# A change to a kernel

A Trainium2 kernel in raw Bass. Each change is traced through the code before it is run; then its result is given, and at the end why.

## The inputs

The reference program's inputs, by name, type and shape:

~~~text
L0_attn_x: float32 [2, 2048, 256]
L0_attn_ln1_g: float32 [256]
L0_attn_ln1_b: float32 [256]
L0_attn_in_proj_w: float32 [256, 1024]
L0_attn_conv_w: float32 [512, 1, 4]
L0_attn_conv_b: float32 [512]
L0_attn_x_proj_w: float32 [512, 48]
L0_attn_dt_proj_w: float32 [16, 512]
L0_attn_dt_proj_b: float32 [512]
L0_attn_A_log: float32 [512, 16]
L0_attn_D: float32 [512]
L0_attn_out_proj_w: float32 [512, 256]
L0_attn_ln2_g: float32 [256]
L0_attn_ln2_b: float32 [256]
L0_attn_ffn_w1: float32 [256, 1024]
L0_attn_ffn_b1: float32 [1024]
L0_attn_ffn_w2: float32 [1024, 256]
L0_attn_ffn_b2: float32 [256]
L0_ffn_w_gate: float32 [704, 256]
L0_ffn_w_up: float32 [704, 256]
L0_ffn_w_down: float32 [256, 704]
L1_attn_in_proj_weight: float32 [768, 256]
L1_attn_in_proj_bias: float32 [768]
L1_attn_out_proj_weight: float32 [256, 256]
L1_attn_out_proj_bias: float32 [256]
L1_ffn_qweights: int32 [6, 256, 256]
L1_ffn_scales: float32 [6, 256, 16]
L1_ffn_biases: float32 [6, 256]
L1_ffn_lora_a: float32 [6, 32, 256]
L1_ffn_lora_b: float32 [6, 256, 32]
L1_ffn_ln_gamma: float32 [3, 256]
L1_ffn_ln_beta: float32 [3, 256]
~~~

## The kernel

This version passes the check below. Parts that the changes do not touch are left out, as marked.

~~~python
from contextlib import ExitStack
import numpy as np
import concourse.bass as bass
from concourse import mybir
from concourse.alu_op_type import AluOpType as ALU
F32 = mybir.dt.float32
F32R = mybir.dt.float32r
I32 = mybir.dt.int32
ACT = mybir.ActivationFunctionType
AX = mybir.AxisListType
P = 128
B, L, D = 2, 2048, 256
TC = 128
NC = L // TC
TOK = B * TC
DI, NS, RK, NTAP = 512, 16, 16, 4
DG = DI // P
KD = D // P
FF = 1024
FG = FF // P
IQ = 704
IH = IQ // 2
IK = -(-IQ // P)
IL = IQ - (IK - 1) * P
QB = 16
GR = 88
NGP = IQ // GR
NH, HD = 16, 16
QKV = 3 * D
NLIN, LR = 6, 32
NROW = NLIN // 2
EPS = 1e-5
SEG = TC + 1
XW = NTAP - 1 + TC
MAGIC = 1.5 * 2 ** 22
NUDGE = float(1 - 2.0 ** -24)
USES = {
# ... lines 38 to 47 left out
OWN = {"A": -1, "B": -1, "C": -2, "M": 0, "F": 1}
NBANK = 3
NSPREAD = 3
PE_SLOT = {
# ... lines 52 to 68 left out
PERIODS = range(-1, NC + 2)
def there(chunk):
    return 0 <= chunk < NC
def place_of(group, name):
    names = [n for n, _ in USES[group]]
    at = names.index(name)
    who = USES[group][at][1]
    return at + 1, who, sum(w == who for _, w in USES[group][:at + 1])
def count(group, who=None):
    return sum(who is None or w == who for _, w in USES[group])
ORDER = [(_c + OWN[_g], _g, _n) for _c in PERIODS for _s in range(NS) for _g, _n in PE_SLOT.get(_s, [])
         if there(_c + OWN[_g])]
BANK = {_key: _k % NBANK for _k, _key in enumerate(ORDER)}
EARLIER = {_key: ORDER[_k - NBANK] for _k, _key in enumerate(ORDER) if _k >= NBANK}
PER = dict(
    f_stats=4, f_small=10, f_norm=4, u_saved=1, xp_split=1,
    sp_act=2, sp_pool=2, dtw_ready=3, conv_done=3 * DG, xc_ready=2,
    s_bias=1, h_bias=3,
    bc_spread=NS, bc_sbuf=NS, decay_ready=NS, drive_ready=2 * NS, scan_done=NS, hc_done=NS,
    carry_saved=NS, y_summed=NS + 1,
    yg_ready=2, quant_dve=24, quant_pool=6, s0_ready=1, x1_ready=1,
    op_stats=5, x1_stats=5, b0_stats=5, b1_stats=5, b2_stats=5,
    op_rstd=1, x1_rstd=1, b0_rstd=1, b1_rstd=1, b2_rstd=1, xht_ready=1, h_ready=1,
    kv_diff=2, attn_dve=12, attn_exp=2, gate_ready=1, final_ready=2, stored=16,
    x_loaded=16, x_again=16,
)
for _g in USES:
    PER["pe_" + _g] = count(_g)
    PER["act_" + _g] = count(_g, "act")
    PER["dve_" + _g] = count(_g, "dve")
def value(chunk, name, k):
    return (chunk + 1) * PER[name] + k
def program(nc, x, ln1_g, ln1_b, in_proj_w, conv_w, conv_b, x_proj_w, dt_proj_w, dt_proj_b, A_log, Dskip,
# ... lines 102 to 104 left out
    with ctx:
        def sb(name, shape, dt=F32, stack=ctx):
            return stack.enter_context(nc.sbuf_tensor(name, shape, dt))
        def sem(name):
            return ctx.enter_context(nc.semaphore(name))
# ... lines 110 to 126 left out
        b_l = sb("b_l", [P, 3, D])
        cw = sb("cw", [P, DG, NTAP])
        cb = sb("cb", [P, DG])
        dtb = sb("dtb", [P, DG])
        dsk = sb("dsk", [P, DG])
        bf1 = sb("bf1", [P, FG])
        g1c, b1c = sb("g1c", [P, KD]), sb("b1c", [P, KD])
        g2c, b2c = sb("g2c", [P, KD]), sb("b2c", [P, KD])
        lgc, lbc = sb("lgc", [P, 3, KD]), sb("lbc", [P, 3, KD])
        aneg = sb("aneg", [P, DG, NS])
        ident = sb("ident", [P, P])
        pick = sb("pick", [64, 2 * NS], F32R)
        mhalf, epsc, mone = (sb(n, [P, 2]) for n in ("mhalf", "epsc", "mone"))
        zero8 = sb("zero8", [P, DG * B])
        y_ps = [ctx.enter_context(nc.psum_tensor(f"y_ps{j}", [P, DI], F32)) for j in range(2)]
        bc_ps = [ctx.enter_context(nc.psum_tensor(f"bc_ps{k}", [P, 2, TOK], F32)) for k in range(NSPREAD)]
        bank = [ctx.enter_context(nc.psum_tensor(f"bank{k}", [P, 512], F32)) for k in range(NBANK)]
        S = {name: sem(name) for name in PER}
        c_load, c_done, c_prep, c_pe, c_ev, c_pool = (
            sem(n) for n in ("const_loaded", "const_ready", "prep_dve", "prep_pe", "prep_evac", "prep_pool"))
        p_act = sem("prep_act")
        def fp4_dve_scale(v, src, rows, nb, amax, scl, rcp, done, wait):
            v.tensor_reduce(out=amax, in_=src, op=ALU.max, axis=AX.X, apply_absolute_value=True).then_inc(*done)
            wait()
            v.tensor_scalar(scl, amax, 1.0 / 6.0, 1e-12, ALU.mult, ALU.max).then_inc(*done)
            wait()
            v.reciprocal(rcp, scl).then_inc(*done)
            wait()
            v.tensor_scalar(rcp, rcp, NUDGE, None, ALU.mult).then_inc(*done)
        with ExitStack() as pre:
            gate_raw = sb("gate_raw", [GR, 2, NGP, D], F32, pre)
# ... lines 158 to 230 left out
            with nc.Block() as block:
                @block.sync
                def _(sp):
                    with nc.allow_non_contiguous_dma(reason="vectors laid one element a partition, once"):
                        for dst, src in loads:
                            sp.dma_start(dst, src).then_inc(c_load, 16)
                @block.gpsimd
                def _(pool):
                    nc.gpsimd.memset(ident[:, :], 0.0).then_inc(c_done, 1)
                    nc.gpsimd.memset(mhalf[:, :], -0.5).then_inc(c_done, 1)
                    nc.gpsimd.memset(epsc[:, :], EPS).then_inc(c_done, 1)
                    nc.gpsimd.memset(mone[:, :], -1.0).then_inc(c_done, 1)
                    nc.gpsimd.memset(zero8[:, :], 0.0).then_inc(c_done, 1)
                    pool.wait_ge(c_done, 5)
                    nc.gpsimd.affine_select(out=ident[:, :], in_=ident[:, :], compare_op=ALU.not_equal, fill=1.0,
                                            base=0, pattern=[[-1, P]], channel_multiplier=1).then_inc(c_done, 1)
                    for name in PER:
                        pool.sem_inc(S[name], PER[name])
                    pool.wait_ge(c_load, 16 * n_loads)
                    for n, (src, rows, nb) in enumerate(quants):
                        pool.wait_ge(c_prep, 6 * n + 4)
                        nc.gpsimd.tensor_tensor(src, src, q_rcp[0:rows, 0:nb, None].to_broadcast([rows, nb, QB]),
                                                ALU.mult).then_inc(c_pool, 1)
                        pool.wait_ge(c_ev2, 2 * n + 2)
                        nc.gpsimd.tensor_tensor(src, src, q_scl[0:rows, 0:nb, None].to_broadcast([rows, nb, QB]),
                                                ALU.mult).then_inc(c_pool, 1)
                @block.vector
                def _(dve):
                    v = nc.vector
                    dve.wait_ge(c_load, 16 * n_loads)
                    n_prep = [0]
                    def wait_prep():
                        n_prep[0] += 1
                        dve.wait_ge(c_prep, n_prep[0])
                    for n, (src, rows, nb) in enumerate(quants):
                        if n:
                            dve.wait_ge(c_pool, 2 * n)
                        fp4_dve_scale(v, src, rows, nb, q_amax[0:rows, 0:nb], q_scl[0:rows, 0:nb],
                                      q_rcp[0:rows, 0:nb], (c_prep, 1), wait_prep)
                        n_prep[0] += 1
                        dve.wait_ge(c_pool, 2 * n + 1)
                        m = qt[0:rows, 0, 0:nb * QB].rearrange("p (s b) -> p s b", b=QB)
                        v.tensor_scalar(m.bitcast(I32), src.bitcast(I32), 0x7F800000, None,
                                        ALU.bitwise_and).then_inc(c_prep, 1)
                        wait_prep()
                        v.tensor_scalar(m, m, 1.0, MAGIC, ALU.max, ALU.mult).then_inc(c_prep, 1)
                        wait_prep()
                        v.tensor_tensor(src, src, m, ALU.add).then_inc(c_ev2, 1)
                        dve.wait_ge(c_ev2, 2 * n + 1)
                        v.tensor_tensor(src, src, m, ALU.subtract).then_inc(c_ev2, 1)
                    v.tensor_scalar(l_raw[:, :, :], q_raw[:, :, :, :].rearrange("p i k d -> p (i k) d"),
                                    1.0 / 7.5, -1.0, ALU.mult, ALU.add).then_inc(c_prep, 1)
                    wait_prep()
                    lv = l_raw[:, :, :].rearrange("p i (s b) -> p (i s) b", b=QB)
                    v.tensor_tensor(lv, lv, sc_raw[:, :, :].rearrange("p i s -> p (i s)")[:, :, None]
                                    .to_broadcast([P, NLIN * KD * D // QB, QB]), ALU.mult).then_inc(c_prep, 1)
                    wait_prep()
                    dve.wait_ge(p_act, 1)
                    v.tensor_scalar(aneg[:, :, :], aneg[:, :, :], -1.0, None, ALU.mult).then_inc(c_prep, 1)
                    dve.wait_ge(c_done, 6)
                    v.tensor_copy(pick[0:32, :], ident[0:32, 0:32]).then_inc(c_prep, 1)
                    v.tensor_copy(pick[32:64, :], ident[32:64, 32:64]).then_inc(c_prep, 1)
                    for g in range(DG):
                        v.tensor_scalar(d_diag[:, g, :], ident[:, :], dsk[:, g:g + 1], None, ALU.mult)\
                            .then_inc(c_prep, 1)
                @block.scalar
                def _(act):
                    act.wait_ge(c_load, 16 * n_loads)
                    nc.scalar.activation(aneg[:, :, :], al_raw[:, :, :], ACT.Exp).then_inc(p_act, 1)
                    for n, (dst, parts) in enumerate(turns):
                        act.wait_ge(c_pe, n + 1)
                        rows, cols = parts[0][2], sum(p[1] for p in parts)
                        nc.scalar.activation(dst, bank[n % NBANK][0:rows, 0:cols], ACT.Copy).then_inc(c_ev, 1)
                    for n, (i, k) in enumerate(folds):
                        act.wait_ge(c_pe, n_turns + n + 1)
                        nc.scalar.activation(w_l[:, i, k, :], bank[(n_turns + n) % NBANK][:, 0:D], ACT.Copy)\
                            .then_inc(c_ev, 1)
                @block.tensor
                def _(pe):
                    pe.wait_ge(c_load, 16 * n_loads)
                    pe.wait_ge(c_done, 6)
                    pe.wait_ge(c_pool, 2 * len(quants))
                    for n, (dst, parts) in enumerate(turns):
                        if n >= NBANK:
                            pe.wait_ge(c_ev, n - NBANK + 1)
                        for src, rows, cols, at in parts:
                            last = nc.tensor.transpose(bank[n % NBANK][0:cols, at:at + rows], src,
                                                       ident[0:rows, 0:rows])
                        last.then_inc(c_pe, 1)
                    pe.wait_ge(c_prep, 6 * len(quants) + 2)
                    pe.wait_ge(c_ev, n_turns)
                    for n, (i, k) in enumerate(folds):
                        m = n_turns + n
                        if n >= NBANK:
                            pe.wait_ge(c_ev, m - NBANK + 1)
                        dst = bank[m % NBANK]
                        for j in range(KD):
                            nc.tensor.matmul(dst[:, j * P:(j + 1) * P], l_raw[:, i * KD + j, k * P:(k + 1) * P],
                                             ident[:, :], start=(j == 0), stop=False, skip_group_check=True)
                        nc.tensor.matmul(dst[:, 0:D], la_raw[:, i, k * P:(k + 1) * P], lb_t[:, i, :],
                                         start=False, stop=True, skip_group_check=True).then_inc(c_pe, 1)
        x_t = sb("x_t", [P, B, D])
        xn = [sb(f"xn{p}", [P, B, D]) for p in range(2)]
        xhf = sb("xhf", [P, B, D])
        u_t = sb("u_t", [P, KD, B, XW])
        u_now = u_t[:, :, :, NTAP - 1:XW]
        xq_t = sb("xq_t", [P, KD, B, TC])
        sz = [sb(f"sz{p}", [P, B, DI]) for p in range(2)]
        xc = sb("xc", [P, DG, TOK])
        dt = [sb(f"dt{p}", [P, DG, TOK]) for p in range(2)]
        wx = [sb(f"wx{p}", [P, DG, TOK]) for p in range(2)]
        bc = [sb(f"bc{p}", [64, TOK], F32R) for p in range(2)]
        dtl = sb("dtl", [80, TOK])
        decay = [sb(f"decay{k}", [P, DG * B, SEG]) for k in range(4)]
        drive = [sb(f"drive{k}", [P, DG * B, SEG]) for k in range(2)]
        bc_sb = [sb(f"bc_sb{k}", [P, TOK]) for k in range(2)]
        carry = sb("carry", [P, NS, DG * B])
        wide = sb("wide", [P, FG, TOK])
        tmp_l, tmp_u = wide[:, 0:4, :], wide[:, 4:8, :]
        yg_t = wide[:, 0:4, :]
        xht = sb("xht", [P, B, D])
        s0 = sb("s0", [P, B, D])
        s0b = sb("s0b", [P, B, D])
        hb = sb("hb", [P, B, D])
        op_a = sb("op_a", [P, KD, TOK])
        op_b = sb("op_b", [P, KD, TOK])
        hq = sb("hq", [P, B, IQ])
        lin = sb("lin", [P, B, QKV])
# ... lines 359 to 375 left out
        def filled(group, chunk, name):
            return S["pe_" + group], value(chunk, "pe_" + group, place_of(group, name)[0])
        def emptied(group, chunk, name):
            _, who, k = place_of(group, name)
            return S[f"{who}_{group}"], value(chunk, f"{who}_{group}", k)
        def dense(group, chunk, name):
            return bank[BANK[chunk, group, name]]
        def spread(chunk, n):
            return bc_ps[(chunk * NS + n) % NSPREAD]
        def fl(buf):
            return buf[:, :, :].rearrange("p j d -> p (j d)")
        def pe_body(pe, c):
# ... lines 388 to 390 left out
            def bank_free(group, chunk, name):
                g, at, n = (EARLIER[chunk, group, name][k] for k in (1, 0, 2))
                return emptied(g, at, n)
            def turn(dst, pieces, group):
                for n, src in enumerate(pieces):
                    rows = src.shape[1]
                    last = t.transpose(dst[0:rows, n * P:(n + 1) * P], src, ident[:, :])
                last.then_inc(S["pe_" + group], 1)
            def token_blocks(buf):
                return [buf[:, j, k * P:(k + 1) * P] for k in range(KD) for j in range(B)]
            def tokens(dst, lhs, rhs, kp, group, row=None):
                for j in range(B):
                    for k in range(kp):
                        last = t.matmul(dst[:, j * D:(j + 1) * D], lhs(k, j), rhs(k),
                                        start=(k == 0 and j == 0), stop=(row is None and k == kp - 1),
                                        skip_group_check=True)
                if row is not None:
                    last = t.matmul(dst[:, 0:B * D], ident[0:NROW, row:row + 1].to_broadcast([NROW, P]),
                                    b_rows[:, None, :].to_broadcast([NROW, B, D]), start=False, stop=True,
                                    skip_group_check=True)
                last.then_inc(S["pe_" + group], 1)
            def tile_of(buf):
                return lambda k, j: buf[:, k, j * P:(j + 1) * P]
# ... lines 414 to 445 left out
                    tokens(dst, tile_of(op_b), lambda k: w_l[:, 0, k, :], KD, "B", 0)
# ... lines 447 to 458 left out
                    tokens(dst, tile_of(op_a), lambda k: w_l[:, 1, k, :], KD, "B")
# ... lines 460 to 467 left out
                    tokens(dst, tile_of(op_b), lambda k: w_l[:, 2, k, :], KD, "B", 1)
                else:
                    pe.wait_ge(*emptied("B", tc, "ctxT"))
                    tokens(dst, tile_of(prod), lambda k: w_ao[:, k, :], KD, "B")
# ... lines 472 to 550 left out
            def sum_y(hc, stop):
                for j in range(B):
                    for g in range(DG):
                        last = t.matmul(y_ps[j][:, g * P:(g + 1) * P], hc[:, g * B + j, 1:SEG], ident[:, :],
                                        start=False, stop=stop, is_transpose=True, skip_group_check=True)
                last.then_inc(S["y_summed"], 1)
            def skip_y():
                for j in range(B):
                    for g in range(DG):
                        last = t.matmul(y_ps[j][:, g * P:(g + 1) * P], xc[:, g, j * P:(j + 1) * P], d_diag[:, g, :],
                                        start=(g == 0), stop=False, skip_group_check=True)
                last.then_inc(S["y_summed"], 1)
            def broadcast(chunk, n):
                at = chunk * NS + n - NSPREAD
                if at >= 0:
                    pe.wait_ge(S["hc_done"], value(at // NS, "hc_done", at % NS + 1))
                dst = spread(chunk, n)
                for k, r in enumerate((n, NS + n)):
                    last = t.matmul(dst[:, k, :], pick[:, r:r + 1].to_broadcast([64, P]), bc[chunk % 2][:, :],
                                    start=(k == 0), stop=True, skip_group_check=True)
                last.then_inc(S["bc_spread"], 1)
            for s in range(NS):
                if tail and s == 0:
                    pe.wait_ge(S["hc_done"], value(tc, "hc_done", NS))
                    sum_y(decay[(NS - 1) % 4], True)
                if scan and s == 1:
# ... lines 577 to 579 left out
                if scan and s:
                    pe.wait_ge(S["hc_done"], value(c, "hc_done", s))
                    sum_y(decay[(s - 1) % 4], False)
                if scan and s + 2 < NS:
# ... lines 584 to 603 left out
        def act_body(act, c):
# ... lines 605 to 607 left out
            def two(dst, src, func, scale, bias, group):
                for k in range(2):
                    last = a_.activation(dst(k), src[:, k * TOK:(k + 1) * TOK], func, scale=scale(k), bias=bias(k))
                last.then_inc(S["act_" + group], 1)
            def copy(dst, src, group):
                a_.activation(dst[:, :, :].rearrange("p a n -> p (a n)"), src[:, :], ACT.Copy).then_inc(S["act_" + group], 1)
            def gelu_block(group, chunk, blk):
                act.wait_ge(*filled(group, chunk, f"b{blk}T"))
                two(lambda k: op_a[:, k, :], dense(group, chunk, f"b{blk}T"), ACT.Gelu, lambda k: lgc[:, blk, k:k + 1],
                    lambda k: lbc[:, blk, k:k + 1], group)
            def norm(dst, src, scale, bias):
                for j in range(B):
                    a_.activation(dst[:, j, :], src[:, j, :], ACT.Identity, scale=f_sm[:, scale, j:j + 1],
                                  bias=f_sm[:, bias, j:j + 1]).then_inc(S["f_norm"], 1)
            def state(chunk, n):
                act.wait_ge(S["bc_spread"], value(chunk, "bc_spread", n + 1))
                act.wait_ge(S["drive_ready"], value(chunk, "drive_ready", 2 * (n - 1)))
                a_.activation(bc_sb[n % 2][:, :], spread(chunk, n)[:, 0, :], ACT.Copy).then_inc(S["bc_sbuf"], 1)
                if n >= 4:
                    act.wait_ge(S["y_summed"], value(chunk, "y_summed", n - 2))
                else:
                    act.wait_ge(S["y_summed"], value(chunk - 1, "y_summed", NS + n - 2))
                for g in range(DG):
                    last = a_.activation(decay[n % 4][:, g * B:(g + 1) * B, 1:SEG],
                                         dt[chunk % 2][:, g, :].rearrange("p (b t) -> p b t", b=B), ACT.Exp,
                                         scale=aneg[:, g, n:n + 1])
                last.then_inc(S["decay_ready"], 1)
            def save_carry(chunk, n):
                act.wait_ge(S["scan_done"], value(chunk, "scan_done", n + 1))
                a_.activation(carry[:, n, :], drive[n % 2][:, :, SEG - 1], ACT.Copy).then_inc(S["carry_saved"], 1)
            for s in range(NS):
                if scan and s + 1 < NS:
                    state(c, s + 1)
                if front and s == NS - 1:
                    act.wait_ge(S["dtw_ready"], value(fc, "dtw_ready", 3))
                    state(fc, 0)
                if scan and s:
# ... lines 645 to 647 left out
                if last_tail:
# ... lines 649 to 652 left out
                    if s == 9:
                        act.wait_ge(*emptied("C", uc, "b2b"))
                        if tail:
                            act.wait_ge(S["x1_ready"], value(tc, "x1_ready", 1))
                        a_.activation(gate[:, :, :], h[p][:, :, :], ACT.Silu).then_inc(S["gate_ready"], 1)
                if scan:
                    if s == 2:
                        act.wait_ge(*filled("M", c, "xqT"))
                        a_.activation(xq_t[:, :, :, :].rearrange("p k b t -> p (k b t)"), dense("M", c, "xqT")[:, :],
                                      ACT.Copy).then_inc(S["act_M"], 1)
                    if s in (3, 4):
                        j = s - 3
# ... lines 665 to 668 left out
                if tail:
                    if s == 1:
                        for m in range(2):
                            act.wait_ge(*filled("A", tc, f"ygT{m}"))
                            a_.activation(yg_t[:, 2 * m:2 * m + 2, :].rearrange("p a n -> p (a n)"),
                                          dense("A", tc, f"ygT{m}")[:, :], ACT.Copy).then_inc(S["act_A"], 1)
                    if s == 4:
                        act.wait_ge(*filled("A", tc, "u2T"))
# ... lines 677 to 700 left out
                if front:
# ... lines 702 to 718 left out
                    if s == 8:
                        for m in range(2):
                            act.wait_ge(*emptied("F", fc, f"xi{2 * m + 1}"))
                            xm = xc[:, 2 * m:2 * m + 2, :].rearrange("p a n -> p (a n)")
                            a_.activation(xm, xm, ACT.Silu).then_inc(S["xc_ready"], 1)
                        for j in range(B):
                            act.wait_ge(*filled("F", fc, f"z{j}"))
# ... lines 726 to 731 left out
                    if s == 9:
                        act.wait_ge(*filled("F", fc, "xp"))
                        b_ = dense("F", fc, "xp")
                        act.wait_ge(S["bc_spread"], value(c - 1, "bc_spread", NS) if c > 0 else 0)
                        a_.activation(bc[q][:, :], b_[0:64, 0:TOK], ACT.Copy)
                        a_.activation(dtl[64:80, :], b_[64:80, 0:TOK], ACT.Copy).then_inc(S["xp_split"], 1)
                if scan and s == 10:
                    for m in range(3):
                        act.wait_ge(*filled("M", c, f"hqT{m}"))
                        b_ = dense("M", c, f"hqT{m}")
                        if m < 2:
                            a_.activation(hq_t[:, 2 * m:2 * m + 2, :].rearrange("p a n -> p (a n)"), b_[:, :],
                                          ACT.Copy).then_inc(S["act_M"], 1)
                        else:
                            a_.activation(hq_t[:, 4, :], b_[:, 0:TOK], ACT.Copy)
                            a_.activation(hq_t[0:IL, 5, :], b_[0:IL, TOK:2 * TOK], ACT.Copy).then_inc(S["act_M"], 1)
                if scan and s == 11:
                    act.wait_ge(*filled("M", c, "dn"))
                    if last_tail:
                        act.wait_ge(S["final_ready"], value(uc, "final_ready", 1))
                    if tail:
                        act.wait_ge(S["x1_ready"], value(tc, "x1_ready", 1))
                    a_.activation(fl(gate), dense("M", c, "dn")[:, :], ACT.Silu).then_inc(S["act_M"], 1)
                if front and s == 11:
                    if tail:
                        act.wait_ge(*filled("A", tc, "f2"))
                    if there(c - 1):
                        act.wait_ge(S["decay_ready"], value(c - 1, "decay_ready", NS))
                    for m in range(2):
                        act.wait_ge(*filled("F", fc, f"dt{m}"))
                        b_ = dense("F", fc, f"dt{m}")
                        for k in range(2):
                            g = 2 * m + k
                            a_.activation(tmp_l[:, g, :], b_[:, k * TOK:(k + 1) * TOK], ACT.Abs, bias=dtb[:, g:g + 1])
                            last = a_.activation(dt[q][:, g, :], b_[:, k * TOK:(k + 1) * TOK], ACT.Relu,
                                                 bias=dtb[:, g:g + 1])
                        last.then_inc(S["act_F"], 1)
                    act.wait_ge(*emptied("F", fc, "dt1"))
                    if there(c - 1):
                        act.wait_ge(S["drive_ready"], value(c - 1, "drive_ready", 2 * NS))
                    a_.activation(wx[q][:, :, :], tmp_l, ACT.Exp, scale=-1.0).then_inc(S["sp_act"], 1)
                    act.wait_ge(S["sp_act"], value(fc, "sp_act", 1))
                    a_.activation(tmp_l, wx[q][:, :, :], ACT.Ln, bias=1.0).then_inc(S["sp_act"], 1)
        def pool_body(pool, c):
            g_ = nc.gpsimd
            tc, uc, fc, p, q = c - 1, c - 2, c + 1, c % 2, (c + 1) % 2
            scan, tail, front = there(c), there(tc), there(fc)
            def drive_state(chunk, n):
                pool.wait_ge(S["bc_sbuf"], value(chunk, "bc_sbuf", n + 1))
                pool.wait_ge(S["hc_done"], value(chunk, "hc_done", n - 1))
                pool.wait_ge(S["carry_saved"], value(chunk, "carry_saved", n - 1))
                d = drive[n % 2]
                g_.tensor_tensor(d[:, :, 0], carry[:, n, :], zero8[:, :], ALU.add).then_inc(S["drive_ready"], 1)
                g_.tensor_tensor(d[:, :, 1:SEG].rearrange("p (g b) t -> p g b t", b=B),
                                 wx[chunk % 2][:, :, :].rearrange("p g (b t) -> p g b t", b=B),
                                 bc_sb[n % 2][:, :].rearrange("p (b t) -> p b t", b=B)[:, None, :, :]
                                 .to_broadcast([P, DG, B, TC]), ALU.mult).then_inc(S["drive_ready"], 1)
            def blocks(buf, n):
                return buf[:, 0:n, None].to_broadcast([P, n, QB])
            def scale_in(chunk, src, dst, nb, dve_at):
                pool.wait_ge(S["quant_dve"], value(chunk, "quant_dve", dve_at))
                g_.tensor_tensor(dst, src, blocks(rcp, nb), ALU.mult).then_inc(S["quant_pool"], 1)
            def scale_out(chunk, src, dst, nb, dve_at):
                pool.wait_ge(S["quant_dve"], value(chunk, "quant_dve", dve_at))
                g_.tensor_tensor(dst, src, blocks(scl, nb), ALU.mult).then_inc(S["quant_pool"], 1)
            def bias_h(chunk, blk):
                g_.tensor_tensor(hb[:, :, :], h[chunk % 2][:, :, :], b_l[:, blk, None, :].to_broadcast([P, B, D]),
                                 ALU.add).then_inc(S["h_bias"], 1)
            def root(name, of, chunk):
                pool.wait_ge(S[of], value(chunk, of, 5))
                g_.tensor_tensor(rstd[:, :], veps[:, :], mhalf[:, :], ALU.pow).then_inc(S[name], 1)
            for s in range(NS):
                if scan and s + 1 < NS:
                    drive_state(c, s + 1)
                if front and s == NS - 1:
                    pool.wait_ge(S["dtw_ready"], value(fc, "dtw_ready", 3))
                    drive_state(fc, 0)
                if scan:
                    if s == 1:
                        qv = q1[:, 0:B * D].rearrange("p (s b) -> p s b", b=QB)
                        scale_out(c, qv, qv, B * D // QB, 8)
                    if s in (5, 7):
                        j = (s - 5) // 2
                        if j == 0:
                            pool.wait_ge(*filled("M", c, "xqT"))
                        scale_in(c, hq[:, j, :].rearrange("p (s b) -> p s b", b=QB),
                                 q1.rearrange("p (s b) -> p s b", b=QB), IQ // QB, 12 + 8 * j)
                    if s in (6, 9):
                        j = (s - 6) // 3
                        scale_out(c, q1.rearrange("p (s b) -> p s b", b=QB),
                                  hq[:, j, :].rearrange("p (s b) -> p s b", b=QB), IQ // QB, 16 + 8 * j)
                if tail and s == 11:
                    pool.wait_ge(*emptied("B", tc, "qkv3"))
                    if scan:
                        pool.wait_ge(*filled("M", c, "hqT2"))
                    for part, dst in ((1, kd_), (2, vd_)):
                        pv = [lin[:, j, :].rearrange("p (h c d) -> p h c d", c=3, d=HD)[:, :, part, :] for j in range(B)]
                        g_.tensor_tensor(dst.rearrange("p (h d) -> p h d", d=HD), pv[0], pv[1],
                                         ALU.subtract).then_inc(S["kv_diff"], 1)
                if front:
                    if s == 3:
                        pool.wait_ge(S["f_stats"], value(fc, "f_stats", 4))
                        pool.wait_ge(S["f_norm"], value(fc - 1, "f_norm", 4))
                        mean, var = f_mv[:, :, 0], f_mv[:, :, 1]
                        r = [f_sm[:, k, :] for k in range(8)]
# ... lines 837 to 848 left out
                        for k, step in enumerate(steps):
                            if k:
                                pool.wait_ge(S["f_small"], value(fc, "f_small", k))
                            step().then_inc(S["f_small"], 1)
                    if s == 12:
                        pool.wait_ge(S["sp_act"], value(fc, "sp_act", 1))
                        g_.tensor_scalar(tmp_u, wx[q][:, :, :], 1.0, -1.0, ALU.add, ALU.add).then_inc(S["sp_pool"], 1)
                        pool.wait_ge(S["sp_pool"], value(fc, "sp_pool", 1))
                        g_.tensor_tensor(tmp_u, wx[q][:, :, :], tmp_u, ALU.subtract).then_inc(S["sp_pool"], 1)
                    if s == 15:
                        if tail:
                            pool.wait_ge(S["attn_dve"], value(tc, "attn_dve", 12))
                        scale_in(fc, xn[q][:, :, :].rearrange("p j (s b) -> p (j s) b", b=QB),
                                 q1[:, 0:B * D].rearrange("p (s b) -> p s b", b=QB), B * D // QB, 4)
                if tail:
                    if s == 2:
                        root("op_rstd", "op_stats", tc)
                        g_.tensor_tensor(s0b[:, :, :], s0[:, :, :], b_f2[:, None, :].to_broadcast([P, B, D]),
                                         ALU.add).then_inc(S["s_bias"], 1)
                    if s == 9:
                        pool.wait_ge(S["h_ready"], value(tc, "h_ready", 1))
                        if there(uc):
                            pool.wait_ge(*emptied("C", uc, "b2b"))
                        bias_h(tc, 0)
                    if s == 14:
                        pool.wait_ge(*emptied("B", tc, "b0b"))
                        bias_h(tc, 1)
                    if s == 7:
                        root("x1_rstd", "x1_stats", tc)
                    if s == 10:
                        root("b0_rstd", "b0_stats", tc)
                    if s == 15:
                        root("b1_rstd", "b1_stats", tc)
                if there(uc) and s == 4:
                    root("b2_rstd", "b2_stats", uc)
                    pool.wait_ge(*emptied("C", uc, "b1b"))
                    bias_h(uc, 2)
        def dve_body(dve, c):
            v = nc.vector
            tc, uc, fc, p, q = c - 1, c - 2, c + 1, c % 2, (c + 1) % 2
            scan, tail, last_tail, front = there(c), there(tc), there(uc), there(fc)
            def scan_state(n):
                dve.wait_ge(S["decay_ready"], value(c, "decay_ready", n + 1))
                dve.wait_ge(S["drive_ready"], value(c, "drive_ready", 2 * n + 2))
                dec, drv = decay[n % 4], drive[n % 2]
                v.tensor_tensor_scan(drv[:, :, :].rearrange("p s t -> p (s t)"), dec[:, :, :].rearrange("p s t -> p (s t)"),
                                     drv[:, :, :].rearrange("p s t -> p (s t)"), 0.0, ALU.mult, ALU.add)\
                    .then_inc(S["scan_done"], 1)
                dve.wait_ge(S["scan_done"], value(c, "scan_done", n + 1))
                dve.wait_ge(S["bc_spread"], value(c, "bc_spread", n + 1))
                v.tensor_tensor(dec[:, :, 1:SEG].rearrange("p (g b) t -> p g b t", b=B),
                                drv[:, :, 1:SEG].rearrange("p (g b) t -> p g b t", b=B),
                                spread(c, n)[:, 1, :].rearrange("p (b t) -> p b t", b=B)[:, None, :, :]
                                .to_broadcast([P, DG, B, TC]), ALU.mult).then_inc(S["hc_done"], 1)
            def stats(src, st, mv, name, chunk):
                for j in range(B):
                    v.bn_stats(st[:, j, :], src[:, j, :]).then_inc(S[name], 1)
                dve.wait_ge(S[name], value(chunk, name, 2))
                for j in range(B):
                    v.bn_aggr(mv[:, j, :], st[:, j, :]).then_inc(S[name], 1)
            def norm_stats(src, name, chunk):
                stats(src, t_st, t_mv, name, chunk)
                dve.wait_ge(S[name], value(chunk, name, 4))
                v.tensor_scalar(veps[:, :], t_mv[:, :, 1], EPS, None, ALU.add).then_inc(S[name], 1)
            def norm_apply(dst, src, name, chunk, done):
                dve.wait_ge(S[name], value(chunk, name, 1))
                for j in range(B):
                    last = v.tensor_scalar(dst[:, j, :], src[:, j, :], t_mv[:, j, 0:1], rstd[:, j:j + 1],
                                           ALU.subtract, ALU.mult)
                last.then_inc(S[done], 1)
            def halves(b_):
                return b_[:, :].rearrange("p (j d) -> p j d", j=B)
            def quant_scale(chunk, src, nb, base):
                n = [base]
                def wait():
                    n[0] += 1
                    dve.wait_ge(S["quant_dve"], value(chunk, "quant_dve", n[0]))
                fp4_dve_scale(v, src, P, nb, amax[:, 0:nb], scl[:, 0:nb], rcp[:, 0:nb], (S["quant_dve"], 1), wait)
            def quant_round(chunk, cols, base, pool_at):
                a, m = q1[:, 0:cols], q2[:, 0:cols]
                dve.wait_ge(S["quant_pool"], value(chunk, "quant_pool", pool_at))
                v.tensor_scalar(m.bitcast(I32), a.bitcast(I32), 0x7F800000, None, ALU.bitwise_and)\
                    .then_inc(S["quant_dve"], 1)
                dve.wait_ge(S["quant_dve"], value(chunk, "quant_dve", base + 1))
                v.tensor_scalar(m, m, 1.0, MAGIC, ALU.max, ALU.mult).then_inc(S["quant_dve"], 1)
                dve.wait_ge(S["quant_dve"], value(chunk, "quant_dve", base + 2))
                v.tensor_tensor(a, a, m, ALU.add).then_inc(S["quant_dve"], 1)
                dve.wait_ge(S["quant_dve"], value(chunk, "quant_dve", base + 3))
                v.tensor_tensor(a, a, m, ALU.subtract).then_inc(S["quant_dve"], 1)
            def head(buf, j, part):
                return buf[:, j, :].rearrange("p (h c d) -> p h c d", c=3, d=HD)[:, :, part, :]
            def up_times_gate(j):
                for half in range(2):
                    dve.wait_ge(*filled("M", c, f"u{j}{half}"))
                    dve.wait_ge(*emptied("M", c, f"g{j}{half}"))
                    hs = hq[:, j, half * IH:(half + 1) * IH]
                    v.tensor_tensor(hs, hs, dense("M", c, f"u{j}{half}")[:, 0:IH], ALU.mult).then_inc(S["dve_M"], 1)
            def add_block(group, chunk, blk):
                name = f"b{blk}b"
                dve.wait_ge(*filled(group, chunk, name))
                dve.wait_ge(S["h_bias"], value(chunk, "h_bias", blk + 1))
                v.tensor_tensor(fl(h[chunk % 2]), dense(group, chunk, name)[:, :], fl(hb), ALU.add)\
                    .then_inc(S["dve_" + group], 1)
            def tail_slot(s):
# ... lines 953 to 957 left out
                if s == 2:
                    dve.wait_ge(*filled("A", tc, "op"))
                    dve.wait_ge(S["f_norm"], value(tc, "f_norm", 4))
                    v.tensor_tensor(fl(s0), dense("A", tc, "op")[:, :], fl(xn[q]), ALU.add).then_inc(S["dve_A"], 1)
                    dve.wait_ge(*emptied("A", tc, "op"))
                    norm_stats(s0, "op_stats", tc)
                if s == 3:
                    norm_apply(xht, s0, "op_rstd", tc, "xht_ready")
                if s == 7:
                    dve.wait_ge(*filled("A", tc, "f2"))
                    dve.wait_ge(S["s_bias"], value(tc, "s_bias", 1))
                    v.tensor_tensor(fl(s0), dense("A", tc, "f2")[:, :], fl(s0b), ALU.add).then_inc(S["dve_A"], 1)
                    dve.wait_ge(*emptied("A", tc, "f2"))
                    dve.wait_ge(*emptied("M", tc, "dn"))
                    v.tensor_tensor(s0[:, :, :], s0[:, :, :], gate[:, :, :], ALU.mult).then_inc(S["s0_ready"], 1)
                    dve.wait_ge(S["s0_ready"], value(tc, "s0_ready", 1))
                    dve.wait_ge(S["x_again"], value(tc, "x_again", 16))
                    v.tensor_tensor(x1[q][:, :, :], x1[q][:, :, :], s0[:, :, :], ALU.add).then_inc(S["x1_ready"], 1)
                    dve.wait_ge(S["x1_ready"], value(tc, "x1_ready", 1))
                    norm_stats(x1[q], "x1_stats", tc)
# ... lines 978 to 982 left out
                if s == 11:
                    norm_apply(xht, halves(dense("B", tc, "b0a")), "b0_rstd", tc, "dve_B")
                    for k in range(4):
# ... lines 986 to 989 left out
                        v.tensor_tensor(lin[:, j, half * 384:(half + 1) * 384], dense("B", tc, f"qkv{k}")[:, 0:384],
                                        b_qkv[:, half * 384:(half + 1) * 384], ALU.add).then_inc(S["dve_B"], 1)
                if s == 12:
                    dve.wait_ge(S["kv_diff"], value(tc, "kv_diff", 2))
# ... lines 994 to 1003 left out
                    dve.wait_ge(S["attn_dve"], value(tc, "attn_dve", 3))
                    v.tensor_scalar(sd[:, 2, :], sd[:, 1, :], 0.0, None, ALU.min).then_inc(S["attn_dve"], 1)
                    v.tensor_scalar(sd[:, 3, :], sd[:, 1, :], 0.0, None, ALU.max).then_inc(S["attn_dve"], 1)
                if s == 13:
                    dve.wait_ge(S["attn_exp"], value(tc, "attn_exp", 2))
                    v.tensor_tensor(sd[:, 6, :], sd[:, 4, :], sd[:, 5, :], ALU.add).then_inc(S["attn_dve"], 1)
                    dve.wait_ge(S["attn_dve"], value(tc, "attn_dve", 6))
                    v.reciprocal(sd[:, 7, :], sd[:, 6, :]).then_inc(S["attn_dve"], 1)
# ... lines 1012 to 1020 left out
                    for j in range(B):
                        v.tensor_tensor(cx[j], cx[j], head(lin, 1, 2), ALU.add).then_inc(S["attn_dve"], 1)
                    add_block("B", tc, 0)
                if s == 15:
# ... lines 1025 to 1029 left out
                    v.tensor_tensor(s1[:, :, :], halves(dense("B", tc, "ao")), b_ao[:, None, :].to_broadcast([P, B, D]),
                                    ALU.add).then_inc(S["dve_B"], 1)
            def last_slot(s):
                if s == 0:
# ... lines 1034 to 1043 left out
                if s == 10:
                    dve.wait_ge(S["gate_ready"], value(uc, "gate_ready", 1))
                    v.tensor_tensor(s1[:, :, :], s1[:, :, :], gate[:, :, :], ALU.mult).then_inc(S["final_ready"], 1)
                    dve.wait_ge(S["final_ready"], value(uc, "final_ready", 1))
                    v.tensor_tensor(s1[:, :, :], s1[:, :, :], x1[p][:, :, :], ALU.add).then_inc(S["final_ready"], 1)
            def conv(m):
                for tap in range(NTAP):
# ... lines 1051 to 1068 left out
            def front_slot(s):
# ... lines 1070 to 1079 left out
                if s == 13:
                    dve.wait_ge(S["sp_act"], value(fc, "sp_act", 2))
                    v.tensor_tensor(dt[q][:, :, :], dt[q][:, :, :], tmp_l, ALU.add).then_inc(S["dtw_ready"], 1)
                    dve.wait_ge(S["sp_pool"], value(fc, "sp_pool", 2))
                    dve.wait_ge(S["dtw_ready"], value(fc, "dtw_ready", 1))
                    v.tensor_tensor(dt[q][:, :, :], dt[q][:, :, :], tmp_u, ALU.add).then_inc(S["dtw_ready"], 1)
                    dve.wait_ge(S["dtw_ready"], value(fc, "dtw_ready", 2))
                    v.tensor_tensor(wx[q][:, :, :], dt[q][:, :, :], xc[:, :, :], ALU.mult).then_inc(S["dtw_ready"], 1)
                if s == 14:
                    quant_scale(fc, xn[q][:, :, :].rearrange("p j (s b) -> p (j s) b", b=QB), B * D // QB, 0)
# ... lines 1090 to 1130 left out
                sp.wait_ge(S["final_ready"], value(uc, "final_ready", 2))
                sp.dma_start(ov[uc], s1[:, :, :]).then_inc(S["stored"], 16)
        with nc.Block() as block:
            @block.sync
            def _(sp):
                for c in PERIODS:
                    sp_body(sp, c)
                sp.wait_ge(S["stored"], value(NC - 1, "stored", 16))
            @block.gpsimd
            def _(pool):
                nc.gpsimd.memset(carry[:, :, :], 0.0).then_inc(c_done, 1)
                nc.gpsimd.memset(u_t[:, :, :, 0:NTAP - 1].rearrange("p k b t -> p (k b) t"), 0.0).then_inc(c_done, 1)
                pool.wait_ge(c_done, 8)
                for c in PERIODS:
                    pool_body(pool, c)
            @block.scalar
            def _(act):
                for c in PERIODS:
                    act_body(act, c)
            @block.tensor
            def _(pe):
                for c in PERIODS:
                    pe_body(pe, c)
            @block.vector
            def _(dve):
                for k in range(4):
                    nc.vector.memset(decay[k][:, :, 0], 0.0).then_inc(c_prep, 1)
                dve.wait_ge(c_prep, 6 * 3 + 5 + DG + 4)
                for c in PERIODS:
                    dve_body(dve, c)
_INS = ['L0_attn_x', 'L0_attn_ln1_g', 'L0_attn_ln1_b', 'L0_attn_in_proj_w', 'L0_attn_conv_w', 'L0_attn_conv_b',
# ... lines 1162 to 1167 left out
def kernel(**inputs):
# ... lines 1169 to 1172 left out
    for name in _INS:
        a = np.ascontiguousarray(inputs[name])
        arrays[f"in_{name}_dram"] = a
        args.append(nc.dram_tensor(f"in_{name}_dram", a.shape, mybir.dt.from_np(a.dtype), kind="ExternalInput").ap())
    o = nc.dram_tensor("out_0_dram", (B, L, D), F32, kind="ExternalOutput").ap()
# ... lines 1178 to 1181 left out
~~~

## The check

Each version is built for the chip and then run in the instruction-level simulator with its race detector on. The run must end, and the outputs must be finite and agree with the reference within bounds. A version can fail by a data race, a semaphore race, a deadlock, NaN or inf, wrong values, a read of memory that it has not written, or a refusal by the build. The simulator fills memory that was never written with NaN and refuses most reads of bytes that still belong to an earlier tile. The race detector takes semaphore waits and drains, with what follows from them, as order. Queue order serves between TensorE's matmuls and transposes, except in the row-tile case below; on another engine it does not order a compute instruction's write after an earlier compute instruction's read, whatever the distance. It also counts as data races, when nothing orders them, two engines on one PSUM bank and 32-partition quadrant, reads included; two matmuls from different row tiles of one tiling mode into one bank and quadrant; and two Pool instructions in which different Q7 cores both read or both write the same 16 partitions, the cores being counted from each operand's start partition. A wait on an engine's compute instruction covers its earlier compute instructions. Most reads of SBUF or PSUM bytes last written under another tensor's name are refused, padding included.

## Change 1, to the kernel above

~~~diff
--- before.py
+++ after.py
@@ -84,7 +84,7 @@
     f_stats=4, f_small=10, f_norm=4, u_saved=1, xp_split=1,
     sp_act=2, sp_pool=2, dtw_ready=3, conv_done=3 * DG, xc_ready=2,
     s_bias=1, h_bias=3,
-    bc_spread=NS, bc_sbuf=NS, decay_ready=NS, drive_ready=2 * NS, scan_done=NS, hc_done=NS,
+    bc_spread=NS, decay_ready=NS, drive_ready=NS, carry_in=NS, scan_done=NS, hc_done=NS,
     carry_saved=NS, y_summed=NS + 1,
     yg_ready=2, quant_dve=24, quant_pool=6, s0_ready=1, x1_ready=1,
     op_stats=5, x1_stats=5, b0_stats=5, b1_stats=5, b2_stats=5,
@@ -137,7 +137,6 @@
         ident = sb("ident", [P, P])
         pick = sb("pick", [64, 2 * NS], F32R)
         mhalf, epsc, mone = (sb(n, [P, 2]) for n in ("mhalf", "epsc", "mone"))
-        zero8 = sb("zero8", [P, DG * B])
         y_ps = [ctx.enter_context(nc.psum_tensor(f"y_ps{j}", [P, DI], F32)) for j in range(2)]
         bc_ps = [ctx.enter_context(nc.psum_tensor(f"bc_ps{k}", [P, 2, TOK], F32)) for k in range(NSPREAD)]
         bank = [ctx.enter_context(nc.psum_tensor(f"bank{k}", [P, 512], F32)) for k in range(NBANK)]
@@ -240,8 +239,7 @@
                     nc.gpsimd.memset(mhalf[:, :], -0.5).then_inc(c_done, 1)
                     nc.gpsimd.memset(epsc[:, :], EPS).then_inc(c_done, 1)
                     nc.gpsimd.memset(mone[:, :], -1.0).then_inc(c_done, 1)
-                    nc.gpsimd.memset(zero8[:, :], 0.0).then_inc(c_done, 1)
-                    pool.wait_ge(c_done, 5)
+                    pool.wait_ge(c_done, 4)
                     nc.gpsimd.affine_select(out=ident[:, :], in_=ident[:, :], compare_op=ALU.not_equal, fill=1.0,
                                             base=0, pattern=[[-1, P]], channel_multiplier=1).then_inc(c_done, 1)
                     for name in PER:
@@ -287,7 +285,7 @@
                     wait_prep()
                     dve.wait_ge(p_act, 1)
                     v.tensor_scalar(aneg[:, :, :], aneg[:, :, :], -1.0, None, ALU.mult).then_inc(c_prep, 1)
-                    dve.wait_ge(c_done, 6)
+                    dve.wait_ge(c_done, 5)
                     v.tensor_copy(pick[0:32, :], ident[0:32, 0:32]).then_inc(c_prep, 1)
                     v.tensor_copy(pick[32:64, :], ident[32:64, 32:64]).then_inc(c_prep, 1)
                     for g in range(DG):
@@ -308,7 +306,7 @@
                 @block.tensor
                 def _(pe):
                     pe.wait_ge(c_load, 16 * n_loads)
-                    pe.wait_ge(c_done, 6)
+                    pe.wait_ge(c_done, 5)
                     pe.wait_ge(c_pool, 2 * len(quants))
                     for n, (dst, parts) in enumerate(turns):
                         if n >= NBANK:
@@ -343,7 +341,6 @@
         dtl = sb("dtl", [80, TOK])
         decay = [sb(f"decay{k}", [P, DG * B, SEG]) for k in range(4)]
         drive = [sb(f"drive{k}", [P, DG * B, SEG]) for k in range(2)]
-        bc_sb = [sb(f"bc_sb{k}", [P, TOK]) for k in range(2)]
         carry = sb("carry", [P, NS, DG * B])
         wide = sb("wide", [P, FG, TOK])
         tmp_l, tmp_u = wide[:, 0:4, :], wide[:, 4:8, :]
@@ -620,9 +617,8 @@
                     a_.activation(dst[:, j, :], src[:, j, :], ACT.Identity, scale=f_sm[:, scale, j:j + 1],
                                   bias=f_sm[:, bias, j:j + 1]).then_inc(S["f_norm"], 1)
             def state(chunk, n):
-                act.wait_ge(S["bc_spread"], value(chunk, "bc_spread", n + 1))
-                act.wait_ge(S["drive_ready"], value(chunk, "drive_ready", 2 * (n - 1)))
-                a_.activation(bc_sb[n % 2][:, :], spread(chunk, n)[:, 0, :], ACT.Copy).then_inc(S["bc_sbuf"], 1)
+                act.wait_ge(S["hc_done"], value(chunk, "hc_done", n - 1))
+                a_.activation(drive[n % 2][:, :, 0], carry[:, n, :], ACT.Copy).then_inc(S["carry_in"], 1)
                 if n >= 4:
                     act.wait_ge(S["y_summed"], value(chunk, "y_summed", n - 2))
                 else:
@@ -768,7 +764,7 @@
                         last.then_inc(S["act_F"], 1)
                     act.wait_ge(*emptied("F", fc, "dt1"))
                     if there(c - 1):
-                        act.wait_ge(S["drive_ready"], value(c - 1, "drive_ready", 2 * NS))
+                        act.wait_ge(S["drive_ready"], value(c - 1, "drive_ready", NS))
                     a_.activation(wx[q][:, :, :], tmp_l, ACT.Exp, scale=-1.0).then_inc(S["sp_act"], 1)
                     act.wait_ge(S["sp_act"], value(fc, "sp_act", 1))
                     a_.activation(tmp_l, wx[q][:, :, :], ACT.Ln, bias=1.0).then_inc(S["sp_act"], 1)
@@ -776,16 +772,6 @@
             g_ = nc.gpsimd
             tc, uc, fc, p, q = c - 1, c - 2, c + 1, c % 2, (c + 1) % 2
             scan, tail, front = there(c), there(tc), there(fc)
-            def drive_state(chunk, n):
-                pool.wait_ge(S["bc_sbuf"], value(chunk, "bc_sbuf", n + 1))
-                pool.wait_ge(S["hc_done"], value(chunk, "hc_done", n - 1))
-                pool.wait_ge(S["carry_saved"], value(chunk, "carry_saved", n - 1))
-                d = drive[n % 2]
-                g_.tensor_tensor(d[:, :, 0], carry[:, n, :], zero8[:, :], ALU.add).then_inc(S["drive_ready"], 1)
-                g_.tensor_tensor(d[:, :, 1:SEG].rearrange("p (g b) t -> p g b t", b=B),
-                                 wx[chunk % 2][:, :, :].rearrange("p g (b t) -> p g b t", b=B),
-                                 bc_sb[n % 2][:, :].rearrange("p (b t) -> p b t", b=B)[:, None, :, :]
-                                 .to_broadcast([P, DG, B, TC]), ALU.mult).then_inc(S["drive_ready"], 1)
             def blocks(buf, n):
                 return buf[:, 0:n, None].to_broadcast([P, n, QB])
             def scale_in(chunk, src, dst, nb, dve_at):
@@ -801,11 +787,6 @@
                 pool.wait_ge(S[of], value(chunk, of, 5))
                 g_.tensor_tensor(rstd[:, :], veps[:, :], mhalf[:, :], ALU.pow).then_inc(S[name], 1)
             for s in range(NS):
-                if scan and s + 1 < NS:
-                    drive_state(c, s + 1)
-                if front and s == NS - 1:
-                    pool.wait_ge(S["dtw_ready"], value(fc, "dtw_ready", 3))
-                    drive_state(fc, 0)
                 if scan:
                     if s == 1:
                         qv = q1[:, 0:B * D].rearrange("p (s b) -> p s b", b=QB)
@@ -888,14 +869,22 @@
             tc, uc, fc, p, q = c - 1, c - 2, c + 1, c % 2, (c + 1) % 2
             scan, tail, last_tail, front = there(c), there(tc), there(uc), there(fc)
             def scan_state(n):
+                dec, drv = decay[n % 4], drive[n % 2]
+                if n == 0:
+                    dve.wait_ge(S["dtw_ready"], value(c, "dtw_ready", 3))
+                dve.wait_ge(S["bc_spread"], value(c, "bc_spread", n + 1))
+                dve.wait_ge(S["carry_saved"], value(c, "carry_saved", n - 1))
+                v.tensor_tensor(drv[:, :, 1:SEG].rearrange("p (g b) t -> p g b t", b=B),
+                                wx[c % 2][:, :, :].rearrange("p g (b t) -> p g b t", b=B),
+                                spread(c, n)[:, 0, :].rearrange("p (b t) -> p b t", b=B)[:, None, :, :]
+                                .to_broadcast([P, DG, B, TC]), ALU.mult).then_inc(S["drive_ready"], 1)
+                dve.wait_ge(S["drive_ready"], value(c, "drive_ready", n + 1))
+                dve.wait_ge(S["carry_in"], value(c, "carry_in", n + 1))
                 dve.wait_ge(S["decay_ready"], value(c, "decay_ready", n + 1))
-                dve.wait_ge(S["drive_ready"], value(c, "drive_ready", 2 * n + 2))
-                dec, drv = decay[n % 4], drive[n % 2]
                 v.tensor_tensor_scan(drv[:, :, :].rearrange("p s t -> p (s t)"), dec[:, :, :].rearrange("p s t -> p (s t)"),
                                      drv[:, :, :].rearrange("p s t -> p (s t)"), 0.0, ALU.mult, ALU.add)\
                     .then_inc(S["scan_done"], 1)
                 dve.wait_ge(S["scan_done"], value(c, "scan_done", n + 1))
-                dve.wait_ge(S["bc_spread"], value(c, "bc_spread", n + 1))
                 v.tensor_tensor(dec[:, :, 1:SEG].rearrange("p (g b) t -> p g b t", b=B),
                                 drv[:, :, 1:SEG].rearrange("p (g b) t -> p g b t", b=B),
                                 spread(c, n)[:, 1, :].rearrange("p (b t) -> p b t", b=B)[:, None, :, :]
@@ -1140,7 +1129,7 @@
             def _(pool):
                 nc.gpsimd.memset(carry[:, :, :], 0.0).then_inc(c_done, 1)
                 nc.gpsimd.memset(u_t[:, :, :, 0:NTAP - 1].rearrange("p k b t -> p (k b) t"), 0.0).then_inc(c_done, 1)
-                pool.wait_ge(c_done, 8)
+                pool.wait_ge(c_done, 7)
                 for c in PERIODS:
                     pool_body(pool, c)
             @block.scalar
~~~

### Trace

1. The hunks, in order.
 - `PER`: `bc_sbuf` goes, `drive_ready` falls from 32 to 16 a chunk, `carry_in` (16) is new.
 - `zero8`, its memset and one `c_done` count go; waits 5, 6, 6, 8 become 4, 5, 5, 7.
 - `bc_sb` goes.
 - ACT `state`: waits on `bc_spread` and `drive_ready` and the PSUM copy are replaced by a wait on `hc_done` and a copy of `carry[:, n, :]` into `drive[n % 2][:, :, 0]`.
 - ACT softplus: the guard on `wx[q]` becomes `drive_ready` NS.
 - Pool: `drive_state` and its two calls go.
 - DVE `scan_state`: forms `drv[:, :, 1:SEG]` itself from `wx` and `spread(c, n)[:, 0, :]`, with new waits.

2. `c_done` counts. Four memsets (ident, mhalf, epsc, mone) give 4, `affine_select` gives 5, the carry and `u_t` memsets give 7. The waits are 4, 5, 5, 7, so each matches.

3. Semaphore start values. `for name in PER: pool.sem_inc(S[name], PER[name])` gives `carry_in` 16 and `drive_ready` 16. Chunk 0, n=0 waits for 17 on both, the first real increment. At chunk 15, n=15, the wait is 16*16+16=272, which is 16 + 256 increments. The counts agree.

4. Operands. ACT copies [P, 8] to [P, 8], SBUF to SBUF. The DVE product takes `wx` from SBUF and one PSUM input, within the one-PSUM-input limit that the Trainium skill gives for VectorE. Its views are the [P, 4, 2, 128] shapes that the hc product already uses. SBUF use shrinks.

5. Who writes carry before ACT's first read, in `state(0, 0)`? Pool memsets it, then does `pool.wait_ge(c_done, 7)`. ACT has no direct wait. It does wait on `dtw_ready(0, 3)`; DVE reached that after `sp_pool(0, 2)`, which Pool issued after its `c_done` wait. The memset is ordered before the read.

6. Later carry reads: ACT wrote `carry[n]` in `save_carry(c-1, n)`, and Pool's explicit `carry_saved` wait is gone. `state(c, n)` waits on `hc_done(c, n-1)`, so hc n-2 has finished, and DVE waited on `carry_saved` value (c+1)*16+n-3 before it. The needed count is c*16+n+1, smaller by 12. For n=0 the count 15 of the preceding chunk puts scan 14 behind `carry_saved` 13, with only 1 needed; for n=1 scan 15 had 14, with 2 needed. Every read sees the saved value.

7. Write after read on carry: `save_carry(c, n)` overwrites what `carry_in` n read on the same engine, and queue order does not count. It waits for `scan_done` n+1, and that scan waits for `carry_in` n+1. Closed.

8. Column 0 of drive. The previous user of `drive[n % 2]` is n-2, whose scan wrote the column. `hc_done(c, n-1)` covers hc n-2 and the scan before it. For n=0 the value is 15 of the preceding chunk (scan 14); for n=1 it is all 16 (scan 15). `save_carry` n-2 reads column 128, not 0.

9. Columns 1:SEG, now written by DVE after DVE's own hc n-2 read them. Is there a wait between? In `scan_state(n-1)` DVE waits on `scan_done(c, n)`, its own scan n-1, issued after hc n-2; that wait covers the read. ACT's read of column 128 is covered by `carry_saved(c, n-1)`, which includes save n-2. At n=0 it means 15 saves (index 14), at n=1 all 16. Then `drive_ready` n+1 orders product before scan, and `carry_in` n+1 orders column 0.

10. `wx`. DVE wrote it in its slot 13; scan 0 waits on `dtw_ready(c, 3)`. ACT's next overwrite of the same parity waits on `drive_ready(c-1, NS)`, all 16 products. Both directions are ordered.

11. PSUM. Broadcast n writes `spread` slot n%3 after hc n-3 is done, and both DVE reads of that slot precede that hc's increment. `bc_spread(c, n+1)` now precedes the first read. ACT no longer touches these banks, so no new bank pair arises.

12. Could the stronger ACT wait deadlock? In slot s, `state(c, s+1)` now needs hc s-1. That hc follows scan s-1 on DVE with no wait on ACT between. Scan s-1 needs the decay and `carry_in` of `state(c, s-1)`, slot s-2, plus saves up to s-3. The lines placing `save_carry` are left out; its parameters and the `if scan and s:` guard suggest index s-1, which fits. PE's broadcast s-1 needs only hc s-4. At the seam `state(fc, 0)` in slot 15 needs hc 14, and `state(c, 1)` needs hc 15 of the earlier chunk; neither hc needs that state. No cycle appears in the printed lines.

13. Removed waits as seen by DVE: `drive_ready` from Pool also covered Pool's earlier instructions.
 - `rstd`, `s0b`, `hb` and `tmp_u` have explicit waits (`*_rstd`, `s_bias`, `h_bias`, `sp_pool`).
 - `quant_scale(fc)` at slot 14 overwrites `scl` and `rcp`, which Pool last read in slots 7 and 9. DVE's slot 13 wait on `sp_pool(fc, 2)` covers those, Pool issuing it in slot 12.
 - The middle `quant_scale` calls lie in lines left out. For the second, Pool reads `scl` in slot 6, after the point where the old `drive_state(7)` stood; whether an explicit wait stands there is not shown.

14. Removed waits as seen by Pool: its other writes.
 - `q1` at slot 5 waits for xqT and `quant_dve` 12; at slot 15 `quant_dve(fc, 4)` follows the `sp_pool` chain and, with a tail, `attn_dve` 12.
 - `hb` waits on the emptied b2b, b0b or b1b.
 - `rstd` waits on five stats, which DVE issues after the last norm.
 - `f_sm` waits on `f_norm`, `tmp_u` on `sp_act`.
 None leaned on `drive_state`.

15. Removed waits as seen by ACT. `bc_spread` covered PE work. ACT's printed writes to the PE operands `xq_t`, `yg_t`, `op_a` and `hq_t` follow their own filled waits, and `bc[q]` keeps its `bc_spread` wait. The decay write keeps `y_summed`, and `dt[q]` keeps `decay_ready`.

16. Values. Drive is still wx times the spread B row, column 0 still the carry, decay column 0 still 0. The result is unchanged up to the identity add of zero.

17. Weighing: no fault was found. The riskiest new access is DVE's write of `drv[:, :, 1:SEG]` over data hc n-2 and `save_carry` n-2 read; `dve.wait_ge(S["scan_done"], ...)` of scan n-1 and `dve.wait_ge(S["carry_saved"], value(c, "carry_saved", n - 1))` close it. The remaining doubt is an unseen instruction that relied on Pool's old drive increments for order, which would show as a data race. The forecast is a pass.

Verdict before the run: it passes the check (chance of passing: 85 in 100).

### Result

The version passed the check. It also gave the right result on a Trainium2 chip.

## Why change 1 passed

A near version failed with a data race:

~~~text
RaceCondition: Single-core race (core 0)
WRITE(drive0) without proper synchronization with prior op READ(drive0) which is Activation instruction #78, but this WRITE is only synchronized with Activation instructions through #72.
Prior Instruction I-1629 : ACT Activation wait:S[scan_done]>=17 out=[dt.float32@carry_set:[[128, 128], [1, 8]]] in=[dt.float32@drive0_set+128:[[1032, 128], [129, 8]], 0, 1, 0] func=ActivationFunctionType.Copy  update:S[carry_saved]++1
[cut]
~~~

From that version to this one:

~~~diff
--- before.py
+++ after.py
@@ -874,4 +874,5 @@
                     dve.wait_ge(S["dtw_ready"], value(c, "dtw_ready", 3))
                 dve.wait_ge(S["bc_spread"], value(c, "bc_spread", n + 1))
+                dve.wait_ge(S["carry_saved"], value(c, "carry_saved", n - 1))
                 v.tensor_tensor(drv[:, :, 1:SEG].rearrange("p (g b) t -> p g b t", b=B),
                                 wx[c % 2][:, :, :].rearrange("p g (b t) -> p g b t", b=B),
~~~

The riskiest place is DVE's new product write into `drv[:, :, 1:SEG]`. `drive` has two buffers, so trip n rewrites the one that `save_carry` n-2 reads on ACT at column `SEG - 1`, which is 128. Pool's removed `drive_state` protected this with its own `carry_saved` wait, value `n - 1`. The version keeps that wait on DVE: `dve.wait_ge(S["carry_saved"], value(c, "carry_saved", n - 1))`. In chunk 0 at n=2 it asks for 17, the first save above the starting 16. At n=0 and n=1 it asks for 15 and 16 saves of the preceding chunk, covering saves 14 and 15.

The near version differs by that line alone. Its prior instruction I-1629 waits `scan_done` >= 17 and reads `drive0_set+128`: `save_carry(0, 0)`. The message says the write was ordered only through ACT #72, while the read is #78. The writing instruction is cut; it is likely the n=2 product, the first later write to columns 1 to 128 of `drive0`.

The deciding rule, from the check and the message, is that a write needs a wait chain from an earlier read on another engine. The chip run passed; no chip run of the near version is shown.

The trace in hindsight. The forecast was right. Step 9 decided it: it paired the product write with the column 128 read and closed it by `carry_saved` n-1, counting 15 and 16 saves at n=0 and n=1. One detail was false: step 11 gives the slot as n%3, but `spread` returns `bc_ps[(chunk * NS + n) % NSPREAD]`, which with `NS` 16 and `NSPREAD` 3 equals n%3 only in chunks whose number is a multiple of 3. The reuse distance is still three broadcasts, so the conclusion of step 11 stands. Recounted and holding: `c_done` 4, 5, 5, 7; 272 in step 3; the margin of 12 in step 6; hc s-1 and saves up to s-3 in step 12. Step 12's place for `save_carry`, and the middle `quant_scale` calls of step 13, rested on left-out lines; step 14's "None leaned on `drive_state`" rests partly on them too. The pass settles those doubts for the simulator's check: neither a deadlock nor a race appeared.

To carry over. When work moves to another engine and its old block is removed, carry over each wait that guarded the buffer's earlier readers, unless a wait of the new engine already covers the read, and recount it at the wrap between chunks; here that was the two-slot `drive` and the ACT read of its last column.
